# A change to a kernel

A Trainium2 kernel in raw Bass for eight cores. Each change is traced through the code before it is run; then its result is given, and at the end why.

## The inputs

From the reference program:

~~~python
kernel_name = 'mk_seq_postln_d1_jaxref_2048_a1f835'
~~~

The reference program's inputs, by name, type and shape, before any split over the cores:

~~~text
L0_attn_hidden_states: float32 [16, 2048, 2048]
L0_attn_Wq: float32 [2048, 2048]
L0_attn_bq: float32 [2048]
L0_attn_Wk: float32 [2048, 2048]
L0_attn_bk: float32 [2048]
L0_attn_Wv: float32 [2048, 2048]
L0_attn_bv: float32 [2048]
L0_attn_Wo: float32 [2048, 2048]
L0_attn_bo: float32 [2048]
L0_ffn_gate_up_packed: int32 [11264, 256]
L0_ffn_gate_up_scales: float16 [16, 11264]
L0_ffn_down_packed: int32 [2048, 704]
L0_ffn_down_scales: float16 [44, 2048]
~~~

## The kernel

This version passes the check below. Parts that the changes do not touch are left out, as marked.

~~~python
from contextlib import ExitStack
import numpy as np
import ml_dtypes
import concourse.bass as bass
import concourse.mybir as mybir
from concourse.bass_utils import run_bass_kernel_spmd
F32 = mybir.dt.float32
BF16 = mybir.dt.bfloat16
F16 = mybir.dt.float16
U16 = mybir.dt.uint16
AF = mybir.ActivationFunctionType
ALU = mybir.AluOpType
AX = mybir.AxisListType
D = 2048
NH = 16
HD = 128
SEQ = 2048
BATCH = 16
NCORES = 8
SPC = 2
TOK = SPC * SEQ
# ... lines 22 to 35 left out
TTOK = 512
NTT = TOK // TTOK
LN_EPS = 1e-5
RMS_EPS = 1e-6
# ... lines 40 to 53 stand in the diff
        return None
    return DQ_EARLY + k // 8, k % 8
def _segments(qt, c0, c1):
    marks = {c0, c1}
    for c in range(c0, c1, 512):
# ... lines 59 to 79 left out
def _pv_plan(g):
    kmin = max(0, 4 * g - 4)
    plan = [(16, 16 - kmin, 0, 512)]
    for l in range(4):
        if 4 * g + l >= 5:
            plan.append((0, l, 128 * l, 128 * l + 128))
    for kb in range(kmin, 15):
        q1 = 512 if g == 0 else min(512, 128 * (kb - kmin + 1))
# ... lines 88 to 93 stand in the diff
        return M.get(tag, 0)
    nc = bass.Bass("TRN2", target_bir_lowering=False)
    def din(name, shape, dtype):
        return nc.dram_tensor(name, shape, dtype, kind="ExternalInput")
    def scratch(name, shape, dtype):
        kind = "ExternalOutput" if name in dbg else "Internal"
        return nc.dram_tensor(name, shape, dtype, kind=kind)
# ... lines 101 to 115 left out
    y_out = nc.dram_tensor("y", [TOK, D], F32, kind="ExternalOutput")
    s_xb = scratch("s_xb", [TOK, D], BF16)
    s_at = scratch("s_at", [SPC, NH, 128, SEQ], BF16)
# ... lines 119 to 125 stand in the diff
            nc.sbuf_tensor("arena", [128, AR_BYTES // 2], BF16))
        ARENA_ADDR = nc.lookup_mloc(arena_h).addr
        ESZ = {F32: 4, U16: 2, BF16: 2, F16: 2}
        KB = 1024
        class Cur:
            def __init__(self, base):
                self.o = base
            def take(self, nbytes, align=64):
                self.o = (self.o + align - 1) // align * align
                r = self.o
                self.o += nbytes
                return r
        _tn = [0]
        def tile(cur, rows, cols, dtype):
            off = cur.take(cols * ESZ[dtype])
            _tn[0] += 1
            h = nc.alloc_sbuf_tensor_at(f"tl{_tn[0]}", [rows, cols], dtype,
                                        offset=ARENA_ADDR + off)
            return h[:, :]
        R0 = Cur(0)
        c_id16 = tile(R0, 128, 128, BF16)
# ... lines 147 to 163 left out
        RA = Cur(4 * KB)
        a_xt = [tile(RA, 128, 16 * 512, BF16) for _ in range(4)]
        a_w = [{w: tile(RA, 128, 2048, BF16) for w in "kqv"}
               for _ in range(2)]
        a_kt = [tile(RA, 128, 2048, BF16) for _ in range(2)]
        a_qt = [tile(RA, 128, 2048, BF16) for _ in range(2)]
        a_vt = tile(RA, 128, 2176, BF16)
        a_v = [tile(RA, 128, 2176, BF16) for _ in range(2)]
# ... lines 172 to 180 stand in the diff
        dq_s = tile(RA, 128, 1024, U16)
        dq_out = [tile(RA, 128, 4096, BF16) for _ in range(2)]
        assert RA.o <= AR_BYTES, RA.o
        RO = Cur(4 * KB)
        o_wo = tile(RO, 128, 16 * 2048, BF16)
# ... lines 186 to 192 stand in the diff
        o_bo = tile(ROX, 128, 2048, F32)
        assert ROX.o <= AR_BYTES, ROX.o
        RF = Cur(4 * KB)
        x1j_b = tile(RF, 128, 16 * 512, BF16)
        p3_h = tile(RF, 128, NIT * 512, BF16)
        RY = Cur(RF.o)
        dn_pk = [tile(RY, 128, 1024, U16) for _ in range(2)]
# ... lines 200 to 211 left out
        p3_x1j = [x1j_a, x1j_b]
        assert RF2.o <= 180 * KB, RF2.o
        RF3 = Cur(180 * KB)
        p3_x1r = tile(RF3, 128, 2048, F32)
        p3_sg = [tile(RF3, 128, 512, F32) for _ in range(2)]
        assert RF3.o <= 196 * KB, RF3.o
        psa = lambda n, s: ctx.enter_context(nc.psum_tensor(n, s, F32))
        ps_a = psa("ps_a", [128, 2048])
# ... lines 220 to 228 stand in the diff
                __slots__ = ("h", "n", "name")
            c = Ct()
            c.h = ctx.enter_context(nc.semaphore(name))
            c.n = 0
            c.name = name
            return c
        def mark(c, instr, tag=None, k=1):
            instr.then_inc(c.h, k)
            c.n += k
            if tag is not None:
                M2[tag] = c.n
            return c.n
        s_qkv = mksem("s_qkv")
        s_qev = mksem("s_qev")
        s_sc = mksem("s_sc")
        s_mx = mksem("s_mx")
# ... lines 245 to 250 stand in the diff
        s_bq = mksem("s_bq")
# ... lines 252 to 258 left out
        s_ox1 = mksem("s_ox1")
        s_t3 = mksem("s_t3")
        s_v3 = mksem("s_v3")
        s_c3 = mksem("s_c3")
# ... lines 263 to 274 stand in the diff
        d_gust = [mksem(f"d_gust{i}") for i in range(2)]
        d_dnst = [mksem(f"d_dnst{i}") for i in range(2)]
        d_wo = mksem("d_wo")
        d_bo = mksem("d_bo")
# ... lines 279 to 285 stand in the diff
        d_p3wd = [mksem(f"d_p3wd{i}") for i in range(3)]
        d_p3x1r = mksem("d_p3x1r")
        d_out = [mksem(f"d_out{i}") for i in range(4)]
        def droute(tag):
# ... lines 290 to 293 left out
            if f == "poolcst":
# ... lines 295 to 312 stand in the diff
                return d_pk[int(p[1]) % 2]
# ... lines 314 to 325 left out
            if f == "ox":
# ... lines 327 to 334 stand in the diff
                return d_p3wg[int(p[2]) % 2]
# ... lines 336 to 347 left out
        def dmark(instr, tag):
            return mark(droute(tag), instr, tag, 16)
        def dwait(e, tag):
            if tag in SPECIALS:
                for c, t in SPECIALS[tag]:
                    e.wait_ge(c.h, at(t))
            else:
# ... lines 355 to 362 stand in the diff
            for dst_t, src_t in ((c_eps1, eps1), (c_eps2, eps2), (c_neg1, neg1)):
                dmark(e.dma_start(out=dst_t, in_=src_t[:]), "cst")
# ... lines 365 to 415 stand in the diff
                if j == 0:
                    e.wait_ge(s_qkv.h, at(f"qkv:{12 * NHS - 1}"))
                elif j == 1:
                    e.wait_ge(s_sc.h, at(f"sc:{NGS - 1}"))
# ... lines 420 to 425 left out
            def load_ox(n):
# ... lines 427 to 430 left out
                dmark(e.dma_start(out=o_x[n % 2],
                                  in_=x_in[128 * n:128 * n + 128, :]),
                      f"ox:{n}")
            def store_x1(n):
# ... lines 435 to 442 stand in the diff
                    dwait(e, f"at:{NGRP - 1}")
                    dwait(e, f"at:{NGRP - 2}")
                elif tt == 1:
# ... lines 446 to 456 stand in the diff
                if usb >= 2:
                    e.wait_ge(s_t3.h, at(f"p3_gumm:{tt}:{usb - 2}"))
                elif tt >= 1:
                    e.wait_ge(s_t3.h, at(f"p3_gumm:{tt - 1}:{usb + 20}"))
                else:
                    e.wait_ge(s_pv.h, at(f"pv:{NGRP - 1}"))
# ... lines 463 to 476 left out
            def load_wd(tt, k):
                ob, q = divmod(k, 4)
                n = 16 * tt + k
                if n >= 3:
                    pt, pk = divmod(n - 3, 16)
                    e.wait_ge(s_t3.h, at(f"p3_dmm:{pt}:{pk}"))
                if tt == 0:
                    e.wait_ge(d_dnst[0].h, at(f"dn_q0:{ob}"))
# ... lines 485 to 492 stand in the diff
                    out=p3_wd[n % 3].rearrange("p (i c) -> p i c", c=512),
                    in_=src), f"p3_wd:{tt}:{k}")
            def load_x1r(n):
                if n >= 1:
                    e.wait_ge(s_v3.h, at(f"p3_r2:{n - 1}"))
                else:
                    e.wait_ge(s_or1.h, at(f"or1:{NTI - 1}"))
# ... lines 500 to 510 left out
            dmark(e.dma_start(out=o_bo,
                              in_=bo_in[0:1, :].to_broadcast([128, D])), "bo")
            load_ox(1)
            load_oat(0)
            load_oat(1)
# ... lines 516 to 521 stand in the diff
                if n == 8:
# ... lines 523 to 525 left out
            for tt in range(NTT):
# ... lines 527 to 532 stand in the diff
                        store_out(4 * tt - 4 + (usb - 3) // 2)
                    if usb == 12 and tt + 1 < NTT:
# ... lines 535 to 545 left out
        def _(e):
            dmark(e.dma_start(out=c_id16, in_=idm[:]), "poolcst")
            dmark(e.dma_start(out=c_tri, in_=m_tri[:]), "poolcst")
            dmark(e.dma_start(out=c_trisink, in_=m_trisink[:]), "poolcst")
            M2["poolcst"] = d_poolc.n
            def cast_x(k):
                r0 = SEQ + 64 * k
                dmark(e.dma_start(out=s_xb[r0:r0 + 64, :],
# ... lines 554 to 560 stand in the diff
            def load_w(hs, w, part):
                if hs >= 2:
                    e.wait_ge(s_qkv.h, at(f"qkv:{12 * (hs - 2) + 11}"))
                rows = slice(64 * part, 64 * part + 64)
                dmark(e.dma_start(out=a_w[hs % 2][w][rows],
                                  in_=w_h[w][hs % NH][rows]), f"w:{hs}:{w}")
# ... lines 567 to 591 left out
            def dn_load(n):
# ... lines 593 to 598 left out
                else:
                    e.wait_ge(s_omm.h, at(f"omm:{NTI - 1}"))
# ... lines 601 to 622 left out
            def den(gs):
                hs, qt = head_of(gs)
                two = len(_units(qt)) == 2
                e.wait_ge(s_ex.h, at(f"exq:{gs}"))
# ... lines 627 to 634 left out
            def load_wo(t):
                e.wait_ge(s_qkv.h, at(f"qkv:{12 * (NHS - 1) + 3 * t + 2}"))
# ... lines 637 to 695 left out
        def _(e):
            dwait(e, "poolcst")
            def qkv_mm(hs, step):
                j, dc = divmod(step, 16)
                t, wi = divmod(j, 3)
                idx = 12 * hs + j
                if t == 0 and dc == 0:
# ... lines 703 to 712 stand in the diff
                               a_w[hs % 2]["kqv"[wi]][:, 128 * dc:128 * dc + 128],
                               a_xt[t][:, 512 * dc:512 * dc + 512],
# ... lines 715 to 728 stand in the diff
                    e.wait_ge(s_qev.h, at(f"qev:{12 * hs + 10}"))
                q = a_qt[hs % 2][:, 128 * qt:128 * qt + 128]
                for (a, b, key, mask) in _segments(qt, c0, c1):
                    out = dst[:, a - c0:b - c0]
                    if mask is not None:
                        mt = {"tri": c_tri, "trisink": c_trisink}[mask]
                        e.matmul(out, c_id16, mt, start=True, stop=False)
                    ins = e.matmul(out, q,
                                   a_kt[hs % 2][:, key:key + b - a],
                                   start=(mask is None), stop=True)
                mark(s_sc, ins, f"su:{ui}")
                M2[f"sc:{gs}"] = s_sc.n
            def pv(grp, part):
# ... lines 742 to 755 stand in the diff
                    ins = e.matmul(dst[:, q0:q1],
                                   a_v[hs % 2][:, 128 * vb:128 * vb + 128],
                                   a_pt[grp % 2][:, 512 * slot + q0:
                                                 512 * slot + q1],
                                   start=(i == 0), stop=(i == len(plan) - 1),
                                   skip_group_check=True)
# ... lines 762 to 795 stand in the diff
                        c0 = 512 * h + 128 * (n % 4)
                        ins = e.matmul(
                            ps_o[n % 2][:, 512 * ob:512 * ob + 512],
                            at_t[:, c0:c0 + 128],
# ... lines 800 to 805 stand in the diff
                dwait(e, f"p3_x1j:{tt}")
                for usb in range(22):
                    par = usb % 2
                    dwait(e, f"p3_wg:{tt}:{usb}:1")
                    dwait(e, f"p3_wu:{tt}:{usb}:1")
                    for ol in range(2):
                        isl = 2 * usb + ol
                        gdst, udst = SETB[2 * ol], SETB[2 * ol + 1]
                        if isl >= 2:
                            e.wait_ge(s_v3.h, at(f"p3_h:{tt}:{isl - 2}"))
                        elif tt >= 1:
                            e.wait_ge(s_v3.h, at(f"p3_h:{tt - 1}:{isl + 42}"))
                        else:
                            e.wait_ge(s_or1.h, at(f"or1:{NTI - 1}"))
                        for kk in range(16):
                            cc, j = divmod(kk, 8)
                            ins = e.matmul(
# ... lines 823 to 828 left out
                        for kk in range(16):
                            cc, j = divmod(kk, 8)
                            ins = e.matmul(
# ... lines 832 to 834 left out
                                x1j[:, 512 * kk:512 * kk + 512],
# ... lines 836 to 841 stand in the diff
                    wd = p3_wd[(16 * tt + k) % 3]
                    dwait(e, f"p3_wd:{tt}:{k}")
                    for tc in range(4):
                        if k == 0 and tc == 0:
                            e.wait_ge(s_v3.h, at(f"p3_h:{tt}:43"))
                        if q == 0:
# ... lines 848 to 850 left out
                            elif tt >= 1:
                                e.wait_ge(s_c3.h,
# ... lines 853 to 858 stand in the diff
                                QUAR(tc),
# ... lines 860 to 870 left out
        def _(e):
# ... lines 872 to 874 left out
            def qkv_out(idx):
                hs, j = divmod(idx, 12)
                t, wi = divmod(j, 3)
                h = hs % NH
                src = ps_q[idx % 2]
                e.wait_ge(s_qkv.h, at(f"qkv:{idx}"))
                cols = slice(512 * t, 512 * t + 512)
                if wi == 0:
                    ins = e.activation(a_kt[hs % 2][:, cols], src, AF.Identity,
                                       bias=c_bias["k"][:, h:h + 1], scale=1.0)
                elif wi == 1:
                    ins = e.activation(a_qt[hs % 2][:, cols], src, AF.Identity,
                                       bias=c_bqs[:, h:h + 1], scale=QSCALE)
# ... lines 888 to 894 stand in the diff
                                     bias=c_bias["v"][:, h:h + 1], scale=1.0)
                    ins = e.activation(a_vt[:, 128 + 512 * t:640 + 512 * t],
                                       src, AF.Identity,
                                       bias=c_bias["v"][:, h:h + 1], scale=1.0)
                mark(s_qev, ins, f"qev:{idx}")
            def exps(gs, u):
                hs, qt = head_of(gs)
                c0, c1 = _units(qt)[u]
# ... lines 903 to 910 stand in the diff
                                 bias=stat(gs, NM1), scale=-1.0)
                mark(s_ex, e.activation(
                    a_p[gs % NP][:, p0 + c0:p0 + c1],
                    ps_s[ui % 2][:, 0:c1 - c0], AF.Exp,
                    bias=stat(gs, NM0 + u), scale=1.0,
                    accum_out=stat(gs, DEN0 + u)), f"ex:{ui}")
                M2[f"exq:{gs}"] = s_ex.n
            def pv_out(grp):
# ... lines 919 to 925 stand in the diff
                e.wait_ge(s_pvev.h, at(f"pvev:{grp}"))
# ... lines 927 to 953 stand in the diff
                e.drain()
# ... lines 955 to 970 stand in the diff
                e.drain()
                mark(s_c3, e.activation(st_rstd, st_rstd, AF.Exp,
# ... lines 973 to 985 left out
            for tt in range(NTT):
                for isl in range(NIT):
                    e.wait_ge(s_t3.h, at(f"p3_gmm:{tt}:{isl}"))
                    gsrc = SETB[2 * (isl % 2)]
                    if isl >= 2:
                        e.wait_ge(s_v3.h, at(f"p3_h:{tt}:{isl - 2}"))
                    elif tt >= 1:
                        e.wait_ge(s_v3.h, at(f"p3_h:{tt - 1}:{isl + 42}"))
                    else:
                        e.wait_ge(s_or1.h, at(f"or1:{NTI - 1}"))
# ... lines 996 to 1001 stand in the diff
                            tail_rms(n)
                        elif isl % 4 == 1:
                            tail_rstd(n)
                        elif isl % 4 == 2:
# ... lines 1006 to 1024 left out
        def _(e):
# ... lines 1026 to 1042 left out
            def dq_piece(n, i):
                par = n % 2
                jj, kind = divmod(i, 2)
# ... lines 1046 to 1054 left out
                ins = e.tensor_tensor(
# ... lines 1056 to 1063 left out
            def dn_piece(n, i):
                par = n % 2
                nf = 2 if n % NWB < 5 else 1
                jj, kind = divmod(i, 2)
# ... lines 1068 to 1076 left out
                if nf == 2:
                    dst = dn_out[par].rearrange(
                        "p (j f c) -> p j f c", j=4, f=2)[:, jj]
                else:
                    dst = dn_out[par].rearrange(
                        "p (j f c) -> p j f c", j=8, f=1)[:, jj]
                ins = e.tensor_tensor(
# ... lines 1084 to 1090 left out
            def maxes(gs, u):
                hs, qt = head_of(gs)
                c0, c1 = _units(qt)[u]
                ui = u_index[0]
                u_index[0] += 1
                e.wait_ge(s_sc.h, at(f"su:{ui}"))
                ins = e.tensor_reduce(stat(gs, NM0 + u),
                                      ps_s[ui % 2][:, 0:c1 - c0],
                                      axis=AX.X, op=ALU.max, negate=True)
                if u == 1:
                    e.drain()
                    ins = e.tensor_tensor(stat(gs, NM1), stat(gs, NM0),
                                          stat(gs, NM1), ALU.min)
                mark(s_mx, ins, f"mx:{ui}")
            def normalise(gs):
                hs, qt = head_of(gs)
                us = _units(qt)
                p0 = 128 if qt <= 4 else 124
                p = a_p[gs % NP]
                e.wait_ge(s_den.h, at(f"den:{gs}"))
                if len(us) == 2:
                    e.tensor_scalar(p[:, p0 + us[0][0]:p0 + us[0][1]],
                                    p[:, p0 + us[0][0]:p0 + us[0][1]],
                                    stat(gs, F0C), stat(gs, RDEN),
                                    ALU.mult, ALU.mult)
                a, b = us[-1]
# ... lines 1117 to 1137 stand in the diff
                if n >= 1:
                    e.wait_ge(s_ox1.h, at(f"ox1b:{n - 1}"))
                for q4 in range(4):
                    cols = slice(512 * q4, 512 * q4 + 512)
                    ins = e.tensor_tensor(o_r1[:, cols], ps_o[n % 2][:, cols],
# ... lines 1143 to 1151 left out
                mark(s_ovar, e.tensor_copy(st_var, st_ag[:, 1:2]), f"ovar:{n}")
                e.wait_ge(s_orstd.h, at(f"orstd:{n}"))
# ... lines 1154 to 1159 stand in the diff
                               y[:, 512 * q4:512 * q4 + 512])
# ... lines 1161 to 1188 left out
            for tt in range(NTT):
                for isl in range(NIT):
                    if tt >= 1 and isl < 16:
# ... lines 1192 to 1196 left out
                        elif isl % 4 == 2:
                            tail_nmr(n)
                    e.wait_ge(s_c3.h, at(f"p3_silu:{tt}:{isl}"))
                    e.wait_ge(s_t3.h, at(f"p3_umm:{tt}:{isl}"))
                    mark(s_v3, e.scalar_tensor_tensor(
# ... lines 1202 to 1207 stand in the diff
            for n in range(4 * NTT - 4, 4 * NTT):
# ... lines 1209 to 1247 left out
    gs = np.asarray(inputs["L0_ffn_gate_up_scales"])
# ... lines 1249 to 1271 left out
def _get_nc(dbg=()):
    key = tuple(sorted(dbg))
    if key not in _CACHED:
        _, M = build_program({}, dbg=dbg)
        nc, _ = build_program(M, dbg=dbg)
# ... lines 1277 to 1292 left out
~~~

## The check

Each version is built for the chip and then run in the instruction-level simulator with its race detector on. The run must end, and the outputs must be finite and agree with the reference within bounds. A version can fail by a data race, a semaphore race, a deadlock, NaN or inf, wrong values, a read of memory that it has not written, or a refusal by the build. The simulator fills memory that was never written with NaN and refuses most reads of bytes that still belong to an earlier tile. The race detector takes semaphore waits and drains, with what follows from them, as order. Queue order serves between TensorE's matmuls and transposes, except in the row-tile case below; on another engine it does not order a compute instruction's write after an earlier compute instruction's read, whatever the distance. It also counts as data races, when nothing orders them, two engines on one PSUM bank and 32-partition quadrant, reads included; two matmuls from different row tiles of one tiling mode into one bank and quadrant; and two Pool instructions in which different Q7 cores both read or both write the same 16 partitions, the cores being counted from each operand's start partition. A wait on an engine's compute instruction covers its earlier compute instructions. Most reads of SBUF or PSUM bytes last written under another tensor's name are refused, padding included.

## Change 1, to the kernel above

~~~diff
--- before.py
+++ after.py
@@ -40,14 +40,10 @@
 NHS = SPC * NH
 NGS = 16 * NHS
 NGRP = 4 * NHS
-NP = 5
+NP = 4
 NTI = TOK // 128
 def _units(qt):
-    width = 2048 if qt <= 4 else 4 + 128 * (20 - qt)
-    if width <= 1024:
-        return [(0, width)]
-    cut = 512 if width <= 1536 else 1024
-    return [(0, cut), (cut, width)]
+    return [(0, 2048 if qt <= 4 else 4 + 128 * (20 - qt))]
 def _dq_piece_of(gs):
     k = 8 * gs // DQ_SLOTS
     if 8 * (gs + 1) // DQ_SLOTS == k or DQ_EARLY + k // 8 >= NDQ:
@@ -88,6 +84,31 @@
         plan.append((1 + kb, 1 + kb - kmin, 0, q1))
     return plan
 PV_PLANS = [_pv_plan(g) for g in range(4)]
+def _p_span(qt):
+    return (1, 128, 16) if qt <= 4 else (qt % 4, 0, 21 - qt)
+def _turns(gs):
+    out = []
+    if 2 <= gs < NGS + 2:
+        out += [("p", gs - 2, j) for j in range(1 + (_p_span((gs - 2) % 16)[2] > 8))]
+    hs, qt = divmod(gs, 16)
+    if gs < NGS and qt < 3:
+        out.append(("v", hs, qt))
+    if hs == NH - 2 and qt >= 4:
+        out += [("x", qt - 4, j) for j in range(2)]
+    if hs == NH - 1 and qt < 4:
+        out += [("x", 12 + qt, j) for j in range(2)]
+    return out
+def _turn_numbers():
+    table = {}
+    for gs in range(NGS + 2):
+        for g in _turns(gs):
+            table[g] = len(table)
+    return table
+TURN = _turn_numbers()
+def _on_act(group):
+    kind, _, j = group
+    return kind == "v" or j == 0
+TURN_AT = {k: g for g, k in TURN.items()}
 def build_program(M, dbg=()):
     M2 = {}
     def at(tag):
@@ -119,7 +140,7 @@
     s_wgu = scratch("s_wgu", [2, NOB, 8, 128, 512], BF16)
     s_wdn = scratch("s_wdn", [NIT, 128, 2048], BF16)
     s_x1t = scratch("s_x1t", [TOK, D], F32)
-    s_x1b = scratch("s_x1b", [TOK, D], BF16)
+    s_x1f = scratch("s_x1f", [NTT, 128, 16, 512], BF16)
     with ExitStack() as ctx:
         AR_BYTES = 204 * 1024
         arena_h = ctx.enter_context(
@@ -172,9 +193,10 @@
         a_p = [tile(RA, 128, 2176, BF16) for _ in range(NP)]
         a_pt = [tile(RA, 128, 17 * 512, BF16) for _ in range(2)]
         a_at = [tile(RA, 128, 512, BF16) for _ in range(2)]
-        RX = Cur(RA.o - 2 * 1024 - 2 * 17 * 1024)
+        a_xh = [tile(RA, 128, 1024, BF16) for _ in range(2)]
+        RX = Cur(RA.o - 6 * 1024 - 2 * 17 * 1024)
         b_xb = [tile(RX, 128, 2048, BF16) for _ in range(8)]
-        assert RX.o <= RA.o - 2 * 1024
+        assert RX.o <= RA.o - 6 * 1024
         dq_pk = [tile(RA, 128, 1024, U16) for _ in range(2)]
         dq_sc = [tile(RA, 128, 512, F16) for _ in range(2)]
         dq_m = tile(RA, 128, 1024, U16)
@@ -186,7 +208,8 @@
         o_at = [tile(RO, 128, 16 * 512, BF16) for _ in range(2)]
         o_r1 = tile(RO, 128, 2048, F32)
         o_x1 = [tile(RO, 128, 2048, F32) for _ in range(2)]
-        o_x1b = [tile(RO, 128, 2048, BF16) for _ in range(2)]
+        o_x1b = tile(RO, 128, 2048, BF16)
+        o_xt = tile(RO, 128, 2048, BF16)
         assert RO.o <= 132 * KB, RO.o
         ROX = Cur(180 * KB)
         o_x = [tile(ROX, 128, 2048, F32) for _ in range(2)]
@@ -220,9 +243,13 @@
         ps_b = psa("ps_b", [128, 2048])
         QUAR = lambda i: ps_a[:, 512 * i:512 * i + 512]
         SETB = [ps_b[:, 512 * i:512 * i + 512] for i in range(4)]
-        ps_s = [ps_a[:, 0:1024], ps_a[:, 1024:2048]]
+        ps_s = [ps_a, ps_a]
         ps_q = [ps_b[:, 0:512], ps_b[:, 512:1024]]
-        ps_v = [ps_b[:, 1024:1536], ps_b[:, 1536:2048]]
+        ps_v = ps_b[:, 1024:1536]
+        ps_t = ps_b[:, 1536:2048].bitcast(BF16)
+        ps_x = [ps_a[:, 1024 * i:1024 * i + 1024].bitcast(BF16)
+                for i in range(2)]
+        ps_ot = [ps_a[:, 0:1024].bitcast(BF16), ps_b[:, 0:1024].bitcast(BF16)]
         ps_o = [ps_a, ps_b]
         def mksem(name):
             class Ct:
@@ -245,6 +272,14 @@
         s_ex = mksem("s_ex")
         s_den = mksem("s_den")
         s_nrm = mksem("s_nrm")
+        s_tp = mksem("s_tp")
+        s_tva = mksem("s_tva")
+        s_tvd = mksem("s_tvd")
+        s_xp = mksem("s_xp")
+        s_xe = mksem("s_xe")
+        s_ot = mksem("s_ot")
+        s_ota = mksem("s_ota")
+        s_otd = mksem("s_otd")
         s_pv = mksem("s_pv")
         s_pvev = mksem("s_pvev")
         s_zero = mksem("s_zero")
@@ -263,12 +298,9 @@
         d_cst = mksem("d_cst")
         d_poolc = mksem("d_poolc")
         d_xb = [mksem(f"d_xb{i}") for i in range(4)]
-        d_xt = [mksem(f"d_xt{i}") for i in range(4)]
+        d_xh = [mksem(f"d_xh{i}") for i in range(2)]
         d_x0 = [mksem(f"d_x0{i}") for i in range(8)]
-        d_xs = [mksem(f"d_xs{i}") for i in range(8)]
         d_w = [{w: mksem(f"d_w{w}{i}") for w in "kqv"} for i in range(2)]
-        d_v = [mksem(f"d_v{i}") for i in range(2)]
-        d_pt = [mksem(f"d_pt{i}") for i in range(NP)]
         d_at = [mksem(f"d_at{i}") for i in range(2)]
         d_pk = [mksem(f"d_pk{i}") for i in range(2)]
         d_psc = [mksem(f"d_psc{i}") for i in range(2)]
@@ -279,7 +311,7 @@
         d_oat = [mksem(f"d_oat{i}") for i in range(2)]
         d_ox = [mksem(f"d_ox{i}") for i in range(2)]
         d_x1t = [mksem(f"d_x1t{i}") for i in range(2)]
-        d_x1b = [mksem(f"d_x1b{i}") for i in range(2)]
+        d_x1f = mksem("d_x1f")
         d_p3x1j = [mksem(f"d_p3x1j{i}") for i in range(2)]
         d_p3wg = [mksem(f"d_p3wg{i}") for i in range(2)]
         d_p3wu = [mksem(f"d_p3wu{i}") for i in range(2)]
@@ -295,18 +327,12 @@
                 return d_poolc
             if f == "xb":
                 return d_xb[int(p[1]) % 4]
-            if f == "xt":
-                return d_xt[int(p[1]) % 4]
+            if f == "xh":
+                return d_xh[int(p[1]) % 2]
             if f == "w":
                 return d_w[int(p[1]) % 2][p[2]]
             if f == "x0":
                 return d_x0[int(p[1]) % 8]
-            if f == "xs":
-                return d_xs[int(p[1]) % 8]
-            if f == "v":
-                return d_v[int(p[1]) % 2]
-            if f == "pt":
-                return d_pt[int(p[1]) % NP]
             if f == "at":
                 return d_at[int(p[1]) % 2]
             if f in ("p0_pk", "dn_pk"):
@@ -327,8 +353,8 @@
                 return d_ox[int(p[1]) % 2]
             if f == "x1t":
                 return d_x1t[int(p[1]) % 2]
-            if f == "x1b":
-                return d_x1b[int(p[1]) % 2]
+            if f == "x1f":
+                return d_x1f
             if f == "p3_x1j":
                 return d_p3x1j[int(p[1]) % 2]
             if f == "p3_wg":
@@ -355,8 +381,35 @@
                 e.wait_ge(droute(tag).h, at(tag))
         def head_of(gs):
             return gs // 16, gs % 16
-        def pv_done(gs):
-            return (gs - 8) // 4
+        def wait_turned(e, k):
+            if _on_act(TURN_AT[k]):
+                e.wait_ge(s_tva.h, at(f"tv:{k}"))
+            else:
+                e.wait_ge(s_tvd.h, at(f"tv:{k}"))
+        def turn_dest(group):
+            kind, i, j = group
+            if kind == "p":
+                b0, _, nb = _p_span(i % 16)
+                n = min(8, nb - 8 * j)
+                return a_pt[i // 4 % 2].rearrange("p (b q) -> p b q", q=512)[
+                    :, b0 + 8 * j:b0 + 8 * j + n,
+                    128 * (i % 4):128 * (i % 4) + 128]
+            if kind == "v":
+                n = 8 if j < 2 else 1
+                return a_v[i % 2].rearrange("p (b c) -> p b c", c=128)[
+                    :, 8 * j:8 * j + n, :]
+            return a_xt[i // 4].rearrange("p (c t) -> p c t", c=16)[
+                :, 8 * j:8 * j + 8, 128 * (i % 4):128 * (i % 4) + 128]
+        def turn_source(group):
+            kind, i, j = group
+            if kind == "p":
+                n = min(8, _p_span(i % 16)[2] - 8 * j)
+            elif kind == "v":
+                n = 8 if j < 2 else 1
+            else:
+                n = 8
+            return ps_t[:, 0:128 * n].rearrange(
+                "p (b q) -> p b q", q=128)
         blk = ctx.enter_context(nc.Block())
         @blk.sync
         def _(e):
@@ -365,51 +418,19 @@
             for w in "kqv":
                 dmark(e.dma_start(out=c_bias[w], in_=b_in[w][:]), "cst")
             M2["cst"] = d_cst.n
-            def load_xt(s, t):
-                dwait(e, f"xb:{4 * s + t}")
-                e.wait_ge(s_qkv.h, at(f"qkv:{12 * (NH - 1) + 3 * t + 2}"))
-                t0 = SEQ * s + 512 * t
-                dmark(e.dma_start_transpose(
-                    out=a_xt[t].rearrange("p (c t) -> p c t", c=16),
-                    in_=s_xb[t0:t0 + 512, :]), f"xt:{4 * s + t}")
-            def turn_v(hs):
-                e.wait_ge(s_qev.h, at(f"qev:{12 * hs + 11}"))
-                if hs >= 2:
-                    e.wait_ge(s_pv.h, at(f"pv:{4 * (hs - 2) + 3}"))
-                dmark(e.dma_start_transpose(
-                    out=a_v[hs % 2].rearrange("p (b c) -> p b c", b=17),
-                    in_=a_vt), f"v:{hs}")
-            def turn_p(gs):
-                hs, qt = head_of(gs)
-                grp, l = divmod(gs, 4)
-                kmin = max(0, 4 * (grp % 4) - 4)
-                if l == 0 and grp >= 2:
-                    e.wait_ge(s_pv.h, at(f"pv:{grp - 2}"))
-                e.wait_ge(s_nrm.h, at(f"nrm:{gs}"))
-                if qt <= 4:
-                    b0, nb, src = 1, 16, a_p[gs % NP][:, 128:2176]
-                else:
-                    nb = 21 - qt
-                    b0, src = l, a_p[gs % NP][:, 0:128 * nb]
-                dst = a_pt[grp % 2].rearrange("p (b q) -> p b q", q=512)[
-                    :, b0:b0 + nb, 128 * l:128 * l + 128]
-                dmark(e.dma_start_transpose(out=dst, in_=src), f"pt:{gs}")
-            for i in range(16):
-                t, l = divmod(i, 4)
-                dwait(e, f"x0:{i}")
-                dmark(e.dma_start_transpose(
-                    out=a_xt[t].rearrange("p (c t) -> p c t", c=16)[
-                        :, :, 128 * l:128 * l + 128],
-                    in_=b_xb[i % 8]), f"xs:{i}")
-            for gs in range(NGS):
-                hs, qt = head_of(gs)
-                if qt == 0:
-                    turn_v(hs)
-                if hs == NH - 2 and qt in (5, 9, 13):
-                    load_xt(1, qt // 4 - 1)
-                if hs == NH - 1 and qt == 1:
-                    load_xt(1, 3)
-                turn_p(gs)
+            def load_xh(u):
+                i, half = divmod(u, 2)
+                if half == 0:
+                    dwait(e, f"xb:{4 + i // 4}")
+                if u >= 2:
+                    k = TURN["x", (u - 2) // 2, half]
+                    e.wait_ge(s_tp.h, at(f"tp:{k}"))
+                dmark(e.dma_start(
+                    out=a_xh[half],
+                    in_=s_xb[SEQ + 128 * i:SEQ + 128 * i + 128,
+                             1024 * half:1024 * half + 1024]), f"xh:{u}")
+            for u in range(32):
+                load_xh(u)
             def load_oat(j):
                 s, g = divmod(j, 4)
                 dwait(e, f"at:{4 * (16 * s + 15) + g}")
@@ -435,8 +456,14 @@
                 e.wait_ge(s_ox1.h, at(f"ox1b:{n}"))
                 dmark(e.dma_start(out=s_x1t[128 * n:128 * n + 128, :],
                                   in_=o_x1[n % 2]), f"x1t:{n}")
-                dmark(e.dma_start(out=s_x1b[128 * n:128 * n + 128, :],
-                                  in_=o_x1b[n % 2]), f"x1b:{n}")
+            def store_x1f(n):
+                e.wait_ge(s_ota.h, at(f"ota:{n}"))
+                e.wait_ge(s_otd.h, at(f"otd:{n}"))
+                tt, l = divmod(n, 4)
+                dmark(e.dma_start(
+                    out=s_x1f[tt, :, :, 128 * l:128 * l + 128],
+                    in_=o_xt.rearrange("p (c t) -> p c t", c=16)),
+                    f"x1f:{n}")
             def load_x1j(tt):
                 if tt == 0:
                     e.wait_ge(s_pv.h, at(f"pv:{NGRP - 1}"))
@@ -446,11 +473,10 @@
                     e.wait_ge(s_omm.h, at(f"omm:{NTI - 1}"))
                 else:
                     e.wait_ge(s_t3.h, at(f"p3_gudone:{tt - 2}"))
-                dwait(e, f"x1b:{4 * tt + 2}")
-                dwait(e, f"x1b:{4 * tt + 3}")
-                dmark(e.dma_start_transpose(
+                dwait(e, f"x1f:{4 * tt + 3}")
+                dmark(e.dma_start(
                     out=p3_x1j[tt % 2].rearrange("p (c t) -> p c t", c=16),
-                    in_=s_x1b[512 * tt:512 * tt + 512, :]), f"p3_x1j:{tt}")
+                    in_=s_x1f[tt]), f"p3_x1j:{tt}")
             def load_wgu(tt, usb):
                 gp, sbi = divmod(usb, 2)
                 par = usb % 2
@@ -485,8 +511,7 @@
                     e.wait_ge(d_dnst[1].h, at(f"dn_q1:{ob}"))
                     dwait(e, f"x1t:{NTI - 2}")
                     dwait(e, f"x1t:{NTI - 1}")
-                    dwait(e, f"x1b:{NTI - 2}")
-                    dwait(e, f"x1b:{NTI - 1}")
+                    dwait(e, f"x1f:{NTI - 1}")
                 src = s_wdn[11 * q:11 * q + 11, :,
                             512 * ob:512 * ob + 512].rearrange("t p c -> p t c")
                 dmark(e.dma_start(
@@ -516,6 +541,8 @@
             for n in range(NTI):
                 if n % 4 == 3 and n // 4 + 2 < 8:
                     load_oat(n // 4 + 2)
+                if n >= 1:
+                    store_x1f(n - 1)
                 store_x1(n)
                 if n + 2 < NTI:
                     load_ox(n + 2)
@@ -527,6 +554,8 @@
                 for usb in range(22):
                     if tt >= 1 or usb >= 2:
                         load_wgu(tt, usb)
+                    if tt == 0 and usb == 3:
+                        store_x1f(NTI - 1)
                     if tt >= 1 and usb in (1, 3, 5):
                         load_x1r(4 * tt - 4 + (usb + 1) // 2)
                     if tt >= 1 and usb in (3, 5, 7, 9):
@@ -554,7 +583,7 @@
                                   in_=x_in[r0:r0 + 64, :]), f"xb:{4 + k // 8}")
             def load_x0(i):
                 if i >= 8:
-                    dwait(e, f"xs:{i - 8}")
+                    e.wait_ge(s_xp.h, at(f"xp:{i - 8}"))
                 dmark(e.dma_start(out=b_xb[i % 8],
                                   in_=x_in[128 * i:128 * i + 128, :]),
                       f"x0:{i}")
@@ -703,10 +732,10 @@
                     dwait(e, f"w:{hs}:{'kqv'[wi]}")
                 if dc == 0:
                     if wi == 0 and hs == 0:
-                        for l in range(4):
-                            dwait(e, f"xs:{4 * t + l}")
+                        e.wait_ge(s_xe.h, at(f"xe:{4 * t + 3}"))
                     if wi == 0 and hs == NH:
-                        dwait(e, f"xt:{4 + t}")
+                        wait_turned(e, TURN["x", 4 * t + 3, 0])
+                        wait_turned(e, TURN["x", 4 * t + 3, 1])
                     if idx >= 2:
                         e.wait_ge(s_qev.h, at(f"qev:{idx - 2}"))
                 ins = e.matmul(ps_q[idx % 2],
@@ -715,14 +744,47 @@
                                start=(dc == 0), stop=(dc == 15))
                 if dc == 15:
                     mark(s_qkv, ins, f"qkv:{idx}")
+            def turn_x0(i):
+                dwait(e, f"x0:{i}")
+                if i >= 2:
+                    e.wait_ge(s_xe.h, at(f"xe:{i - 2}"))
+                for c in range(16):
+                    ins = e.matmul(ps_x[i % 2][:, 128 * c:128 * c + 128],
+                                   b_xb[i % 8][:, 128 * c:128 * c + 128],
+                                   c_id16, start=True, stop=True,
+                                   is_transpose=True, skip_group_check=True)
+                mark(s_xp, ins, f"xp:{i}")
+            def turn(group):
+                kind, i, j = group
+                k = TURN[group]
+                if k >= 1:
+                    wait_turned(e, k - 1)
+                if kind == "p":
+                    _, c0, nb = _p_span(i % 16)
+                    src, lo, n = a_p[i % NP], c0 + 1024 * j, min(8, nb - 8 * j)
+                    if j == 0:
+                        e.wait_ge(s_nrm.h, at(f"nrm:{i}"))
+                elif kind == "v":
+                    src, lo, n = a_vt, 1024 * j, 8 if j < 2 else 1
+                    if j == 0:
+                        e.wait_ge(s_qev.h, at(f"qev:{12 * i + 11}"))
+                else:
+                    src, lo, n = a_xh[j], 0, 8
+                    dwait(e, f"xh:{2 * i + j}")
+                for b in range(n):
+                    ins = e.matmul(ps_t[:, 128 * b:128 * b + 128],
+                                   src[:, lo + 128 * b:lo + 128 * b + 128],
+                                   c_id16, start=True, stop=True,
+                                   is_transpose=True, skip_group_check=True)
+                mark(s_tp, ins, f"tp:{k}")
             def scores(gs, u):
                 hs, qt = head_of(gs)
                 c0, c1 = _units(qt)[u]
                 ui = u_index[0]
                 u_index[0] += 1
                 dst = ps_s[ui % 2]
-                if ui >= 2:
-                    e.wait_ge(s_ex.h, at(f"ex:{ui - 2}"))
+                if ui >= 1:
+                    e.wait_ge(s_ex.h, at(f"ex:{ui - 1}"))
                 if qt == 0 and u == 0:
                     e.wait_ge(s_qev.h, at(f"qev:{12 * hs + 9}"))
                 if qt == 12 and u == 0:
@@ -742,14 +804,14 @@
                 hs, g = divmod(grp, 4)
                 plan = PV_PLANS[g]
                 half = (len(plan) + 1) // 2
-                dst = ps_v[grp % 2]
+                dst = ps_v
                 if part == 0:
                     if g == 0:
-                        dwait(e, f"v:{hs}")
-                    for l in range(4):
-                        dwait(e, f"pt:{4 * grp + l}")
-                    if grp >= 2:
-                        e.wait_ge(s_pvev.h, at(f"pvev:{grp - 2}"))
+                        wait_turned(e, TURN["v", hs, 2])
+                    wait_turned(e, TURN["p", 4 * grp + 3, 0])
+                    wait_turned(e, TURN["p", 4 * grp + (3 if g < 3 else 0), 1])
+                    if grp >= 1:
+                        e.wait_ge(s_pvev.h, at(f"pvev:{grp - 1}"))
                 lo, hi = (0, half) if part == 0 else (half, len(plan))
                 for i in range(lo, hi):
                     vb, slot, q0, q1 = plan[i]
@@ -762,34 +824,52 @@
                 if part == 1:
                     mark(s_pv, ins, f"pv:{grp}")
             u_index = [0]
-            for step in range(192):
-                qkv_mm(0, step)
+            for t in range(4):
+                for i in range(4 * t, 4 * t + 4):
+                    turn_x0(i)
+                for step in range(48 * t, 48 * t + 48):
+                    qkv_mm(0, step)
             for gs in range(NGS + 4):
                 hs, qt = head_of(gs)
                 if gs < NGS:
                     scores(gs, 0)
+                groups = _turns(gs)
+                for i in range(max(1, len(groups))):
+                    if groups:
+                        turn(groups[i])
                     if hs + 1 < NHS:
-                        for step in range(12 * qt, 12 * qt + 6):
-                            qkv_mm(hs + 1, step)
-                    if len(_units(qt)) == 2:
-                        scores(gs, 1)
-                    if hs + 1 < NHS:
-                        for step in range(12 * qt + 6, 12 * qt + 12):
+                        n = max(1, len(groups))
+                        for step in range(12 * qt + 12 * i // n,
+                                          12 * qt + 12 * (i + 1) // n):
                             qkv_mm(hs + 1, step)
                 if gs >= 6 and gs % 4 == 2:
                     pv((gs - 6) // 4, 0)
                 if gs >= 6 and gs % 4 == 3:
                     pv((gs - 7) // 4, 1)
+            def turn_x1(n, dst):
+                e.wait_ge(s_ox1.h, at(f"ox1b:{n}"))
+                if dst is ps_ot[0] and n == NTI - 1:
+                    e.wait_ge(s_ota.h, at(f"ota:{n - 1}"))
+                    e.wait_ge(s_otd.h, at(f"otd:{n - 1}"))
+                for c in range(16):
+                    ins = e.matmul(dst[:, 128 * c:128 * c + 128],
+                                   o_x1b[:, 128 * c:128 * c + 128],
+                                   c_id16, start=True, stop=True,
+                                   is_transpose=True, skip_group_check=True)
+                mark(s_ot, ins, f"ot:{n}")
             dwait(e, "wo")
             for n in range(NTI):
                 if n % 4 == 0:
                     dwait(e, f"oat:{n // 4}")
                 if n >= 2:
                     e.wait_ge(s_or1.h, at(f"or1:{n - 2}"))
+                    e.wait_ge(s_ota.h, at(f"ota:{n - 2}"))
+                    e.wait_ge(s_otd.h, at(f"otd:{n - 2}"))
                 elif n == 0:
                     e.wait_ge(s_ex.h, at(f"exq:{NGS - 1}"))
                 else:
                     e.wait_ge(s_pvev.h, at(f"pvev:{NGRP - 1}"))
+                    wait_turned(e, len(TURN) - 1)
                 at_t = o_at[(n // 4) % 2]
                 for h in range(NH):
                     for ob in range(4):
@@ -800,6 +880,8 @@
                             o_wo[:, 2048 * h + 512 * ob:
                                  2048 * h + 512 * ob + 512],
                             start=(h == 0), stop=(h == NH - 1))
+                    if h == 12 and n >= 1:
+                        turn_x1(n - 1, ps_ot[(n - 1) % 2])
                 mark(s_omm, ins, f"omm:{n}")
             for tt in range(NTT):
                 x1j = p3_x1j[tt % 2]
@@ -836,6 +918,8 @@
                                 start=(kk == 0), stop=(kk == 15))
                         mark(s_t3, ins, f"p3_umm:{tt}:{isl}", 1)
                     M2[f"p3_gumm:{tt}:{usb}"] = s_t3.n
+                    if tt == 0 and usb == 1:
+                        turn_x1(NTI - 1, ps_ot[0])
                 M2[f"p3_gudone:{tt}"] = s_t3.n
                 for k in range(16):
                     ob, q = divmod(k, 4)
@@ -853,6 +937,8 @@
                                           at(f"p3_yev:{tt - 1}:3:{tc}"))
                             else:
                                 e.wait_ge(s_or1.h, at(f"or1:{NTI - 2}"))
+                                e.wait_ge(s_ota.h, at(f"ota:{NTI - 1}"))
+                                e.wait_ge(s_otd.h, at(f"otd:{NTI - 1}"))
                         for i in range(11):
                             it = 11 * q + i
                             ins = e.matmul(
@@ -888,7 +974,8 @@
                 else:
                     if t == 0:
                         if hs >= 1:
-                            dwait(e, f"v:{hs - 1}")
+                            k = TURN["v", hs - 1, 2]
+                            e.wait_ge(s_tp.h, at(f"tp:{k}"))
                         else:
                             e.wait_ge(s_zero.h, at("zero"))
                         e.activation(a_vt[:, 124:128], src[:, 0:4], AF.Identity,
@@ -903,8 +990,9 @@
                 ui = u_index[0]
                 u_index[0] += 1
                 p0 = 128 if qt <= 4 else 124
-                if u == 0 and gs >= NP:
-                    dwait(e, f"pt:{gs - NP}")
+                if gs >= NP:
+                    k = TURN["p", gs - NP, int(_p_span((gs - NP) % 16)[2] > 8)]
+                    e.wait_ge(s_tp.h, at(f"tp:{k}"))
                 e.wait_ge(s_mx.h, at(f"mx:{ui}"))
                 if u == 1:
                     e.activation(stat(gs, F0C), stat(gs, NM0), AF.Exp,
@@ -919,7 +1007,7 @@
                 e.wait_ge(s_pv.h, at(f"pv:{grp}"))
                 if grp >= 2:
                     dwait(e, f"at:{grp - 2}")
-                mark(s_pvev, e.activation(a_at[grp % 2], ps_v[grp % 2],
+                mark(s_pvev, e.activation(a_at[grp % 2], ps_v,
                                           AF.Copy), f"pvev:{grp}")
             def at_store(grp):
                 hs, g = divmod(grp, 4)
@@ -927,27 +1015,56 @@
                 dmark(e.dma_start(
                     out=s_at[hs // NH, hs % NH][:, 512 * g:512 * g + 512],
                     in_=a_at[grp % 2]), f"at:{grp}")
+            def x0_out(i):
+                t, l = divmod(i, 4)
+                e.wait_ge(s_xp.h, at(f"xp:{i}"))
+                mark(s_xe, e.activation(
+                    a_xt[t].rearrange("p (c t) -> p c t", c=16)[
+                        :, :, 128 * l:128 * l + 128],
+                    ps_x[i % 2].rearrange("p (c t) -> p c t", c=16), AF.Copy),
+                    f"xe:{i}")
+            def turn_out(group):
+                kind, i, j = group
+                k = TURN[group]
+                e.wait_ge(s_tp.h, at(f"tp:{k}"))
+                if kind == "p" and j == 0 and i % 4 == 0 and i >= 8:
+                    e.wait_ge(s_pv.h, at(f"pv:{i // 4 - 2}"))
+                if kind == "v" and j == 0 and i >= 2:
+                    e.wait_ge(s_pv.h, at(f"pv:{4 * (i - 2) + 3}"))
+                mark(s_tva, e.activation(turn_dest(group), turn_source(group),
+                                         AF.Copy), f"tv:{k}")
             u_index = [0]
             e.wait_ge(s_zero.h, at("zero"))
-            for idx in range(12):
-                qkv_out(idx)
+            for t in range(4):
+                for i in range(4 * t, 4 * t + 4):
+                    x0_out(i)
+                for idx in range(3 * t, 3 * t + 3):
+                    qkv_out(idx)
             for gs in range(NGS + 6):
                 hs, qt = head_of(gs)
-                two = gs < NGS and len(_units(qt)) == 2
+                for group in _turns(gs):
+                    if group[0] == "p" and _on_act(group):
+                        turn_out(group)
                 if gs < NGS:
                     exps(gs, 0)
                 if gs >= 8 and gs % 4 == 0:
                     pv_out((gs - 8) // 4)
                 if gs >= 8 and gs % 4 == 1:
                     at_store((gs - 9) // 4)
-                for half in range(2):
-                    if half == 1 and two:
-                        exps(gs, 1)
-                    if gs < NGS and hs + 1 < NHS:
-                        lo = 12 * qt + 6 * half
-                        for j in range(12):
-                            if lo < 16 * (j + 1) <= lo + 6:
-                                qkv_out(12 * (hs + 1) + j)
+                if gs < NGS and hs + 1 < NHS:
+                    for j in range(12):
+                        if 12 * qt < 16 * (j + 1) <= 12 * qt + 12:
+                            qkv_out(12 * (hs + 1) + j)
+                for group in _turns(gs):
+                    if group[0] != "p" and _on_act(group):
+                        turn_out(group)
+            def x1_out(n):
+                src = ps_ot[n % 2] if n < NTI - 1 else ps_ot[0]
+                e.wait_ge(s_ot.h, at(f"ot:{n}"))
+                if n >= 1:
+                    dwait(e, f"x1f:{n - 1}")
+                mark(s_ota, e.activation(o_xt[:, 0:1024], src[:, 0:1024],
+                                         AF.Copy), f"ota:{n}")
             for n in range(NTI):
                 e.wait_ge(s_ovar.h, at(f"ovar:{n}"))
                 e.activation(st_rstd, st_var, AF.Ln, bias=c_eps1, scale=1.0)
@@ -955,16 +1072,19 @@
                 mark(s_orstd, e.activation(st_rstd, st_rstd, AF.Exp,
                                            scale=-0.5), f"orstd:{n}")
                 e.wait_ge(s_onmr.h, at(f"onmr:{n}"))
+                if n >= 1:
+                    e.wait_ge(s_ot.h, at(f"ot:{n - 1}"))
                 if n >= 2:
                     dwait(e, f"x1t:{n - 2}")
-                    dwait(e, f"x1b:{n - 2}")
                 e.activation(
-                    o_x1b[n % 2].rearrange("t (c j p) -> t c j p", c=2, j=8),
+                    o_x1b.rearrange("t (c j p) -> t c j p", c=2, j=8),
                     o_r1.rearrange("t (c p j) -> t c j p", c=2, j=8),
                     AF.Identity, bias=st_nmr, scale=st_rstd)
                 mark(s_ox1, e.activation(o_x1[n % 2], o_r1, AF.Identity,
                                          bias=st_nmr, scale=st_rstd),
                      f"ox1b:{n}")
+                if n < NTI - 1:
+                    x1_out(n)
             def tail_rms(n):
                 e.wait_ge(s_v3.h, at(f"p3_msq:{n}"))
                 e.activation(st_rstd, st_var, AF.Ln, bias=c_eps2, scale=1.0)
@@ -996,6 +1116,8 @@
                     mark(s_c3, e.activation(p3_sg[isl % 2], gsrc, AF.Silu,
                                         scale=WSC),
                          f"p3_silu:{tt}:{isl}", 1)
+                    if tt == 0 and isl == 3:
+                        x1_out(NTI - 1)
                     if tt >= 1 and isl < 16:
                         n = 4 * tt - 4 + isl // 4
                         if isl % 4 == 0:
@@ -1117,21 +1239,36 @@
                 mark(s_nrm, e.tensor_scalar(
                     p[:, p0 + a:p0 + b], p[:, p0 + a:p0 + b],
                     stat(gs, RDEN), None, ALU.mult), f"nrm:{gs}")
+            def turn_out(group):
+                kind, i, j = group
+                k = TURN[group]
+                e.wait_ge(s_tp.h, at(f"tp:{k}"))
+                if kind == "p" and i % 4 == 0 and i >= 8:
+                    e.wait_ge(s_pv.h, at(f"pv:{i // 4 - 2}"))
+                mark(s_tvd, e.tensor_copy(turn_dest(group), turn_source(group)),
+                     f"tv:{k}")
             u_index = [0]
             for n in range(DQ_EARLY):
                 for i in range(8):
                     dq_piece(n, i)
-            for gs in range(NGS):
-                hs, qt = head_of(gs)
-                maxes(gs, 0)
-                piece = _dq_piece_of(gs)
+            for gs in range(NGS + 2):
+                if gs < NGS:
+                    maxes(gs, 0)
+                if 1 <= gs <= NGS:
+                    normalise(gs - 1)
+                piece = _dq_piece_of(gs) if gs < NGS else None
                 if piece is not None:
                     dq_piece(*piece)
-                if len(_units(qt)) == 2:
-                    maxes(gs, 1)
-                if gs >= 1:
-                    normalise(gs - 1)
-            normalise(NGS - 1)
+                for group in _turns(gs):
+                    if not _on_act(group):
+                        turn_out(group)
+            def x1_out(n):
+                src = ps_ot[n % 2] if n < NTI - 1 else ps_ot[0]
+                e.wait_ge(s_ot.h, at(f"ot:{n}"))
+                if n >= 1:
+                    dwait(e, f"x1f:{n - 1}")
+                mark(s_otd, e.tensor_copy(o_xt[:, 1024:2048],
+                                          src[:, 1024:2048]), f"otd:{n}")
             for n in range(NTI):
                 e.wait_ge(s_omm.h, at(f"omm:{n}"))
                 e.wait_ge(s_xbo.h, at(f"xbo:{n}"))
@@ -1154,6 +1291,8 @@
                 mark(s_onmr, e.scalar_tensor_tensor(
                     st_nmr, st_ag[:, 0:1], -1.0, st_rstd,
                     ALU.mult, ALU.mult), f"onmr:{n}")
+                if n < NTI - 1:
+                    x1_out(n)
             def tail_stats(y):
                 for q4 in range(4):
                     e.bn_stats(st_bn[:, 6 * q4:6 * q4 + 6],
@@ -1202,6 +1341,8 @@
                         p3_h[:, 512 * isl:512 * isl + 512],
                         SETB[2 * (isl % 2) + 1], WSC, p3_sg[isl % 2],
                         ALU.mult, ALU.mult), f"p3_h:{tt}:{isl}", 1)
+                    if tt == 0 and isl == 3:
+                        x1_out(NTI - 1)
                     if tt == 0:
                         for k in range(5 * isl, min(5 * isl + 5, 8 * NDN)):
                             dn_piece(k // 8, k % 8)
~~~

### Trace

1. The diff, hunk by hunk.
- `NP` goes 5 to 4, and `_units` gives one unit of up to 2048 columns per score row.
- `_p_span`, `_turns`, `TURN`, `_on_act` and `TURN_AT` number the transposes and assign each to ACT or DVE.
- `s_x1b` becomes `s_x1f`; `a_xh` is added; `RX` is shifted; `o_x1b` becomes single and `o_xt` is new.
- PSUM: `ps_s` takes all of `ps_a`, `ps_v` is bank 2 of `ps_b`, `ps_t` is bank 3 of `ps_b`, and `ps_x`/`ps_ot` are bf16 views of bank pairs.
- New semaphores are `s_tp`, `s_tva`, `s_tvd`, `s_xp`, `s_xe`, `s_ot`, `s_ota`, `s_otd`, `d_xh` and `d_x1f`. `d_xt`, `d_xs`, `d_v`, `d_pt` and `d_x1b` go.
- Sync loses its transposes and gains `load_xh` and `store_x1f`. Pool's `load_x0` now waits on `xp`.
- PE gains `turn_x0`, `turn` and `turn_x1`. ACT gains `x0_out`, `turn_out` and `x1_out`. DVE gains `turn_out` and `x1_out`.

2. Space. Dropping one `a_p` saves 2176*2 = 4352 bytes and `a_xh` adds 4096, so the arena use falls by 256. `RX` steps back 2 KiB (`a_at`) + 4 KiB (`a_xh`) + 34 KiB (`a_pt`). `b_xb` needs 32 KiB and stays inside `a_pt`. `o_x1b` plus `o_xt` equal the two old tiles.

3. Operands. A transpose writes bf16 from bf16 into a bf16 view, at unit step with 128 columns. By the Trainium skill's PSUM page, a PE transpose of 2-byte elements lands correctly where pairs form aligned words, and bf16 reads by ACT and DVE are legal. Eight blocks are 2048 bytes, one bank. These operands are legal.

4. Opening phase. Is `ps_a` free of `ps_x` when scores start? `scores(0,0)` waits `qev:9`. ACT runs `x0_out(12..15)` before `qkv_out(9)`, so that wait covers the reads. `turn_x0(i)` waits `xe:{i-2}`, which guards the bank pair. Pool's body, and so the place of the `w:0` loads among the `load_x0` calls, is left out; nothing is concluded there.

5. `ps_t` is one buffer: `if k >= 1: wait_turned(e, k - 1)`. PE therefore cannot start turn k until ACT or DVE has evacuated turn k-1. This chains PE to the place of each `turn_out` on those queues, so the queue orders must be walked.

6. Trip gs = 2. `_turns(2)` is `("p",0,0)`, `("p",0,1)`, `("v",0,2)`. PE issues scores(2), p0, four qkv steps, p1, four steps, v, four steps. ACT issues p0 before `exps(2)`. DVE issues p1 after `maxes(2)` and `normalise(1)`, which needs only `exq:1`. ACT issues v last. The next turn on PE is in gs = 3, after all the steps of gs = 2, so ACT's `qkv_out` ahead of v is satisfied. This trip advances.

7. Destinations and reuse. `a_p` reuse waits on the last `tp` of gs-4, which PE issues at gs-2. For `a_pt`, `pv:{i//4-2}` guards both engines, since qt 0, 4, 8 and 12 all have more than 8 blocks. `pv` waits on the j=1 turn of `4*grp+3` for g<3, and of qt 12 (9 blocks) for g=3; DVE order covers the earlier ones. `a_xt[t]` is rewritten from qt 4t+4 on, after PE's steps 48t..48t+47, and the evacuation waits `tp`, which PE completes later. These hold.

8. The x turns put two more groups into one gs, j=0 on ACT and j=1 on DVE. Can ACT reach x j=0 while PE waits for it? ACT's order in one gs is p j=0, `exps`, `pv_out`/`at_store`, then `if 12 * qt < 16 * (j + 1) <= 12 * qt + 12: qkv_out(...)`, and only then `if group[0] != "p" and _on_act(group): turn_out(group)`. PE's order is turn, part of the 12 steps, next turn, and so on. So x j=1 on PE waits for ACT's x j=0, which sits behind a `qkv_out`.

9. Trips at hs = 14 (`NH - 2`), with n = 4 groups p0, p1, x0, x1 and three steps after each.
- qt 4: steps 48..59. No multiple of 16 lies in (48, 60], so ACT has no `qkv_out`. It advances.
- qt 5: steps 60..71. 64 is in range, so `qkv_out` needs step 63, which follows p1 and precedes x0. It advances.
- qt 6: steps 72..83. 80 is in range, so step 79 is needed; steps 78..80 follow x0 and precede x1. It advances.
- qt 7: steps 84..95. 96 is in range, so j = 5 and `qkv_out(12*15+5)` = `qkv_out(185)` waits `qkv:185`. That mark is on dc 15, step 95, in the last part 93..95, after x1.

10. Trip gs = 231 (hs 14, qt 7) in full. `_turns(231)` has p 229 with qt 5 and 16 blocks, so both halves, then `("x",3,0)` and `("x",3,1)`. PE issues scores(231), p0, 84..86, p1, 87..89, x(3,0), 90..92, and then `turn(("x",3,1))`, whose `wait_turned(e, k - 1)` waits on `s_tva` for x(3,0). Steps 93..95 stand behind it on the same queue. ACT has done p0 and `exps(231)`, and stands at `qkv_out(185)`, waiting on `qkv:185` from step 95. Its `turn_out(("x",3,0))` stands behind that.

11. Could another increment release either side? `s_qkv` is incremented only by PE at dc 15, and `s_tva` only by ACT's `turn_out`. The engines take their queues in order; TensorE's pull-ahead of weight loads does not move matmuls. `hs + 1 < NHS` holds (15 < 32), so the steps and the `qkv_out` both exist. The cycle PE → `tva` → ACT → `qkv:185` → PE does not depend on timing.

12. Remaining places, briefly. In the projection phase, PE's loop n waits `ota`/`otd` of n-2, ACT and DVE read different banks of `ps_ot`, and `store_x1f(n-1)` follows its two halves; `x1f` is serialised because `x1_out(n)` waits `x1f:{n-1}`. The last tile uses `ps_a` banks 0 and 1, and the down matmuls wait `ota:31` and `otd:31`. No earlier data race or build refusal appears in the printed lines.

13. Ranking: the only fault found is the wait cycle at gs = 231, certain on every schedule. Nothing wrong was found in the lines leading up to it. The forecast is that the run stops with PE and ACT waiting on each other.

Verdict before the run: it deadlocks (chance of passing: 3 in 100).

### Result

The version deadlocked.

~~~text
DeadlockException: Deadlock detected!
simulate(): machine quiescent with 5 timeline(s) still parked — deadlock:
  Core 0: PE waits for ACT, ACT waits for PE.
  Core 0: PE is stuck at I-14740 (EventSemaphore, just before kernel.py:775): s_tva (Sem108) is 278 and must be >= 279. ACT I-48930 (Activation, kernel.py:1034) would add 1, but comes 3 instructions after I-48927, where ACT is stuck; 345 more instructions would add to it.
  Core 0: ACT is stuck at I-48927 (EventSemaphore, just before kernel.py:983): s_qkv (Sem100) is 185 and must be >= 186. PE I-14752 (Matmult, kernel.py:741) would add 1, but comes 12 instructions after I-14740, where PE is stuck; 198 more instructions would add to it.
  Core 0: SP is stuck at I-168 (EventSemaphore, just before kernel.py:428): s_tp (Sem107) is 470 and must be >= 471. PE I-14749 (Matmult, kernel.py:775) would add 1, but comes 9 instructions after I-14740, where PE is stuck; 585 more instructions would add to it.
  Core 0: DVE is stuck at I-55484 (EventSemaphore, just before kernel.py:1248): s_tp (Sem107) is 470 and must be >= 471. PE I-14749 (Matmult, kernel.py:775) would add 1, but comes 9 instructions after I-14740, where PE is stuck; 585 more instructions would add to it.
  Core 0: PL is stuck at I-3285 (EventSemaphore, just before kernel.py:662): s_ex (Sem104) is 232 and must be >= 233. ACT I-48935 (Activation, kernel.py:1000) would add 1, but comes 8 instructions after I-48927, where ACT is stuck; 279 more instructions would add to it.
~~~

## Trying a fix

Step 10 found it: PE, short of `s_tva` 279, is at `turn(("x",3,1))`; ACT, short of `s_qkv` 186, is at `qkv_out(185)`. ACT must evacuate before `qkv_out`. That one loop also cures gs 235, 239, 242 and 243; at 242 the blocked evacuation is the `v` one.

~~~diff
--- before.py
+++ after.py
@@ -1052,11 +1052,11 @@
                 if gs >= 8 and gs % 4 == 1:
                     at_store((gs - 9) // 4)
+                for group in _turns(gs):
+                    if group[0] != "p" and _on_act(group):
+                        turn_out(group)
                 if gs < NGS and hs + 1 < NHS:
                     for j in range(12):
                         if 12 * qt < 16 * (j + 1) <= 12 * qt + 12:
                             qkv_out(12 * (hs + 1) + j)
-                for group in _turns(gs):
-                    if group[0] != "p" and _on_act(group):
-                        turn_out(group)
             def x1_out(n):
                 src = ps_ot[n % 2] if n < NTI - 1 else ps_ot[0]
~~~

PE starts group idx at least 17 steps after the end of idx-2, and a trip has 12 steps, so its `qev` waits concern earlier trips; the `v` turn's `qev` wait does too. The evacuations can therefore go first without a reverse cycle. No count changes, because the `s_tva` order stays. The risk is a fault hidden behind gs 231: the second sequence, the output projection, or left-out lines that depend on `NP` or on the Pool casts. Chance of passing: 82 in 100.

The patched version passed the check.

The run confirms that the reordered ACT queue gets past gs 231 and the four later trips, with no fault behind them in the simulator; the patched version was not run on a chip. The patch cures the fault. It drops and adds no wait. It gives up only ACT's chance to run a trip's `qkv_out` ahead of its `v` or `x` evacuation. The printed lines show no other fault.

## Why change 1 failed

An instruction behind a blocked wait on its own queue cannot release that wait; the code and the message give this rule. The Trainium skill's overview gives each engine its own instruction stream, joined only by semaphores. Before the change SP's DMA transposes did the turning, so PE held no transpose waiting for an ACT evacuation in the same trip. A chip would hang too (not run).

The trace in hindsight. The forecast was right. Steps 8 to 10 decided it and hold: ACT's queue order was set against PE's, at qt 7, where step 95 ends index 185.

Recounted turns: 467 before gs 231 (416 p, 45 v, 6 x), so x(3,1) is k = 470. ACT's share before x(3,0) is 230 + 45 + 3 = 278. Both match the message.

Step 9 stops at the first blocked trip, and step 13 names only gs 231. The same order also closes the cycle at gs 235, 239, 242 and 243, as the try adds.

Step 6 is loose in one place: `normalise(1)` waits on `den:1`, and it is Pool's `den` that waits on `exq:1`, so Pool's order, partly left out, also stands between them.

Step 4 named Pool's left-out body and concluded nothing from it. The patched version, which differs only in ACT's order, settles in the simulator the doubts about space, operand legality, `a_pt` and `a_p` reuse and the `ps_ot` order in steps 2, 3, 4, 7 and 12.

To carry over. When a single buffer makes a producer engine wait for each evacuation, compare both queues at every trip where the evacuating engine also waits for other work of that producer. The queues deadlock where that work stands behind a group that needs an evacuation which the other engine has queued after its wait for the work, whether that group is the last of the trip (gs 231) or not (gs 242).
